# A change to a kernel

A Trainium2 kernel in raw Bass. Each change is traced through the code before it is run; then its result is given, and at the end why.

## The inputs

From the reference program:

~~~python
kernel_name = 'mk_prb_d1_jaxref_r8_b3f696'
~~~

The reference program's inputs, by name, type and shape:

~~~text
L0_attn_hidden_states: float32 [16, 512, 128]
L0_attn_Wq: float32 [128, 256]
L0_attn_Wk: float32 [128, 256]
L0_attn_Wv: float32 [128, 128]
L0_attn_Wo: float32 [128, 128]
L0_ffn_gate_w: float32 [8, 128]
L0_ffn_lb_bias: float32 [8]
L0_ffn_expert_gate_w: float32 [8, 64, 128]
L0_ffn_expert_up_w: float32 [8, 64, 128]
L0_ffn_expert_down_w: float32 [8, 128, 64]
L0_ffn_shared_gate_w: float32 [128, 128]
L0_ffn_shared_up_w: float32 [128, 128]
L0_ffn_shared_down_w: float32 [128, 128]
~~~

## The kernel

This version passes the check below. Parts that the changes do not touch are left out, as marked.

~~~python
import concourse.bass as bass
from concourse import mybir
from contextlib import ExitStack
NB, S, D = 16, 512, 128
H, F, DV = 16, 16, 8
E, I = 8, 64
P = 128
NC = S // P
NT = NB * NC
GROUP = 4
NG = H // GROUP
UNITS = GROUP + 1
# ... lines 13 to 15 left out
TILES = E * I // P + 1
HID = TILES * P
PARTS = 3
Q_SLOTS = (0, 1, 2, 0, 1, 0)
K_SLOTS = (0, 0, 0, 1, 1, 2)
KROWS = F * len(Q_SLOTS)
VW = 32
LN_EPS, TOP_EPS, ATT_EPS = 1e-5, 1e-8, 1e-9
GONE = 1e30
MASKS = 2 * GROUP + 1
PAIRS, QUADS, HALVES = NB // 2, NB // 4, 2
# ... lines 27 to 35 stand in the diff
WCOLS = UP + HID
def moe_attention_program(nc, x, w_in, w_v, w_o, w_down, w_route, route_bias, out):
    fp32, bf16, fp32r, i32 = mybir.dt.float32, mybir.dt.bfloat16, mybir.dt.float32r, mybir.dt.int32
    ALU, ACT, AX = mybir.AluOpType, mybir.ActivationFunctionType, mybir.AxisListType
    ctx = ExitStack()
    with ctx:
        def sb(name, shape, dt=fp32):
            return ctx.enter_context(nc.sbuf_tensor(name, shape, dt))
        def sem(name):
            return ctx.enter_context(nc.semaphore(name))
# ... lines 46 to 50 left out
        xnT = sb("xnT", [P, NB * S])
# ... lines 52 to 57 left out
        wv_s, wo_s = sb("wv", [P, H * DV]), sb("wo", [P, D])
        wd_s = sb("wd", [P, TILES, D])
        wr_s, bias_s = sb("wr", [P, VW]), sb("route_bias_s", [P, E])
# ... lines 61 to 63 left out
        vp = sb("v_padded", [P, NC, H, VW])
# ... lines 65 to 67 left out
        den, denr, count = sb("den", [P, S // OCT]), sb("denr", [P, S // OCT]), sb("count", [P, S // OCT])
        count_i = sb("count_i", [P, S // OCT], i32)
        ones = sb("ones", [P, S])
        sil = sb("sil", [P, 2, S])
        hid = sb("hid", [P, TILES, S])
        xres, y = sb("xres", [P, NC, D]), sb("y", [P, NC, D])
        ident, ident_b = sb("ident", [P, P]), sb("ident_b", [P, P], bf16)
        expand = sb("expand", [P, TILES - 1, 2, I], bf16)
        unsel = sb("unsel", [P, NT, E])
        unsel_p = sb("unsel_p", [P, NC, P], bf16)
        unselT = sb("unselT", [P, S], bf16)
        logit = sb("logit", [P, NT, E])
        stat = sb("stat", [P, NT, 6])
        mean, var, rstd, tmp = (sb(n, [P, NT]) for n in ("mean", "var", "rstd", "tmp"))
        m1, m2, t1, sw = (sb(n, [P, NT]) for n in ("m1", "m2", "t1", "sw"))
        order = sb("order", [P, E])
        per_e, wmean = sb("per_e", [P, HALVES, 2, E]), sb("wmean", [P, 2, E])
        score, one1, one2, rt = (hid[:, n, :].rearrange("p (c e) -> p c e", e=E) for n in range(4))
        quad_logits = sil[:, 0, :]
        xn = [t[:].rearrange("p (c d) -> p c d", d=D) for t in (num, cum, rec, att)]
        ps_s = ctx.enter_context(nc.psum_tensor("ps_s", [P, 2, 1024], fp32))
        ps_av = ctx.enter_context(nc.psum_tensor("ps_av", [P, S], fp32))
        ps_x = [ctx.enter_context(nc.psum_tensor(f"ps_x{n}", [P, S], fp32)) for n in range(3)]
        (B_SEL, B_VT, B_G0, B_U0, B_G1, B_V, B_U1, B_G2, B_U2, B_G3, B_U3, B_G4, B_U4,
         B_Q0, B_K0, B_Q1, B_K1, B_OUT) = (ps_x[n % 3] for n in range(18))
        B_G, B_U, B_P = (B_G0, B_G1, B_G2, B_G3, B_G4), (B_U0, B_U1, B_U2, B_U3, B_U4), (B_Q0, B_K0, B_Q1, B_K1)
        x_in = [sem(f"x_in{g}") for g in range(len(X_GROUPS))]
        wp_in, wp_hi, wp_split, xn_pool_step, xn_pool = (sem(n) for n in (
            "wp_in", "wp_hi", "wp_split", "xn_pool_step", "xn_pool"))
        wmean_copied, quad_ps, quad_ready = sem("wmean_copied"), sem("quad_ps"), sem("quad_ready")
        rstd_ready = sem("rstd_ready")
        w_in_sem, xt_ready, xn_ready, stats_step, rstd_step = (sem(n) for n in (
            "w_in_sem", "xt_ready", "xn_ready", "stats_step", "rstd_step"))
        biased = sem("biased")
        var_ready, sqrt_ready, xnT_ready, logits_ps, logits_ready = (sem(n) for n in (
            "var_ready", "sqrt_ready", "xnT_ready", "logits_ps", "logits_ready"))
        scores_e, route_step, per_e_ready, wmean_ps, wd_ready = (sem(n) for n in (
            "scores_e", "route_step", "per_e_ready", "wmean_ps", "wd_ready"))
        consts, const_step, w_split, w_split_hi, unsel_ready = (sem(n) for n in (
            "consts", "const_step", "w_split", "w_split_hi", "unsel_ready"))
# ... lines 108 to 116 left out
        gate_ps, up_ps, silu_ready, hid_ready = sem("gate_ps"), sem("up_ps"), sem("silu_ready"), sem("hid_ready")
        v_ps, vp_ready = sem("v_ps"), sem("vp_ready")
        qk_ps, part0_ready, rest_ready, part1_ready, part2_ready = (sem(n) for n in (
            "qk_ps", "part0_ready", "rest_ready", "part1_ready", "part2_ready"))
# ... lines 121 to 125 left out
        stack_in = [sem(f"stack_in{o}") for o in range(NOCT)]
        STACK_DMAS = 9
        xres_in, sums_out, num_in, den_in, recip_out, rec_in, y_out = (sem(n) for n in (
            "xres_in", "sums_out", "num_in", "den_in", "recip_out", "rec_in", "y_out"))
        block = ctx.enter_context(nc.Block())
        def batch_cols(b):
            return bass.ds(b * S, S) if not isinstance(b, int) else slice(b * S, b * S + S)
        def tile_bank(b, t):
            if isinstance(b, int) and b == 0:
                return ps_s[:, t // 2, (t % 2) * S:(t % 2 + 1) * S]
# ... lines 136 to 141 stand in the diff
        def _(sp):
            for g, (k0, k1) in enumerate(X_GROUPS):
                sp.dma_start(xnT[:, 2 * k0 * S:2 * k1 * S].rearrange("p (k d) -> p k d", d=D),
                             x[2 * k0:2 * k1].rearrange("b (c p) d -> p (b c) d", p=P)).then_inc(x_in[g], 16)
                if g == 0:
                    sp.dma_start(w_raw[:, 0:GATE], w_in[:, 0:GATE]).then_inc(wp_in, 16)
            for dst, src in ((wr_s[:, 0:E], w_route), (bias_s[:], route_bias.partition_broadcast(P)),
                             (w_raw[:, GATE:WCOLS], w_in[:, GATE:WCOLS]), (wv_s[:], w_v), (wo_s[:], w_o),
                             (wd_s[:], w_down)):
                sp.dma_start(dst, src).then_inc(w_in_sem, 16)
            def parts_to_dram(b, o):
                sp.wait_ge(part2_ready, b * 4 + 2 * o + 2)
                sp.sem_inc(turns, 1)
                if not isinstance(b, int) or b > 0:
# ... lines 156 to 159 left out
            def stacks_from_dram(b, o):
                sp.wait_ge(parts_out[o], b * 32 + 32)
                if not isinstance(b, int) or b > 0:
# ... lines 163 to 165 left out
                row = 0
                for n in (3, 2, 1):
                    sp.dma_start(q_st[row:row + n * F, o].rearrange("p h s -> p (h s)"),
                                 q_rows[0:n * F]).then_inc(stack_in[o], 16)
                    row += n * F
# ... lines 171 to 173 left out
            def iteration(i, attend, experts, project):
# ... lines 175 to 177 left out
                if experts:
                    if not isinstance(f, int) or f > 0:
# ... lines 180 to 188 left out
                    if not isinstance(f, int) or f > 0:
# ... lines 190 to 194 left out
                    if not isinstance(f, int) or f > 0:
# ... lines 196 to 198 left out
                if project:
# ... lines 200 to 202 left out
                if experts:
# ... lines 204 to 206 left out
            parts_to_dram(0, 0)
            stacks_from_dram(0, 0)
            parts_to_dram(0, 1)
            iteration(0, True, False, True)
            iteration(1, True, True, True)
            with sp.Fori(2, NB - 1) as i:
                iteration(i, True, True, True)
            iteration(NB - 1, True, True, False)
            iteration(NB, False, True, False)
# ... lines 216 to 221 stand in the diff
            nc.gpsimd.memset(expand[:], GONE).then_inc(const_step, 1)
            nc.gpsimd.memset(vp[:], 0.0).then_inc(const_step, 1)
            nc.gpsimd.memset(unsel_p[:], 0.0).then_inc(const_step, 1)
            nc.gpsimd.memset(ones[:], 1.0).then_inc(const_step, 1)
            pool.wait_ge(const_step, 7)
            for m in (ident, ident_b):
                nc.gpsimd.affine_select(out=m[:], in_=m[:], compare_op=ALU.not_equal, fill=1.0, base=0,
                                        pattern=[[-1, P]], channel_multiplier=1).then_inc(consts, 1)
            nc.gpsimd.affine_select(out=expand[:], in_=expand[:], compare_op=ALU.is_equal, fill=0.0, base=0,
                                    pattern=[[-2, TILES - 1], [-1, 2], [0, I]], channel_multiplier=1).then_inc(consts, 1)
            nc.gpsimd.memset(vp[:, :, :, DV:DV + 1], 1.0).then_inc(consts, 1)
            nc.gpsimd.iota(order[:], pattern=[[-1, E]], base=E, channel_multiplier=0,
                           allow_small_or_imprecise_dtypes=True).then_inc(consts, 1)
            nc.gpsimd.iota(count_i[:], pattern=[[1, S // OCT]], base=0, channel_multiplier=S // OCT).then_inc(consts, 1)
# ... lines 236 to 248 left out
                    nc.gpsimd.affine_select(out=v, in_=v, pattern=[[0, GROUP], [1, P]], **keep).then_inc(masked, 1)
            def choose(b):
                if not isinstance(b, int) or b > 0:
                    pool.wait_ge(selT_ps, b)
                    pool.sem_inc(turns, 1)
                chunks = bass.ds(b * NC, NC) if not isinstance(b, int) else slice(b * NC, b * NC + NC)
                nc.gpsimd.tensor_copy(unsel_p[:, :, 0:E], unsel[:, chunks, :]).then_inc(unsel_p_ready, 1)
            def normalise(k):
                pool.wait_ge(rstd_ready, group_of(k) + 1)
# ... lines 258 to 270 stand in the diff
            nc.gpsimd.tensor_copy(w_hi[:, cols], w_raw[:, cols]).then_inc(w_split_hi, 1)
            pool.wait_ge(w_split_hi, 1)
            nc.gpsimd.tensor_tensor(w_lo[:, cols], w_raw[:, cols], w_hi[:, cols].bitcast(fp32),
                                    ALU.subtract).then_inc(w_split, 1)
            def iteration(i):
                for u in range(SLOTS):
                    mask(i, u)
                    if u == SLOTS // 2:
                        choose(i)
            for k in range(*X_GROUPS[1]):
                normalise(k)
            for u in range(SLOTS):
                mask(0, u)
                for k in range(*X_GROUPS[2]):
                    if PAIR_SLOT[k] == u + 2:
                        normalise(k)
            pool.wait_ge(unsel_ready, HALVES)
            choose(0)
            with pool.Fori(1, NB) as i:
                iteration(i)
        @block.scalar
        def _(act):
            def root(g):
                rows = slice(2 * NC * X_GROUPS[g][0], 2 * NC * X_GROUPS[g][1])
                act.wait_ge(var_ready, g + 1)
                nc.scalar.activation(tmp[:, rows], var[:, rows], ACT.Sqrt).then_inc(sqrt_ready, 1)
            def transposed(k):
                for b in (2 * k, 2 * k + 1):
                    act.wait_ge(xt_ready, b + 1)
                    nc.scalar.activation(xnT[:, batch_cols(b)], ps_x[b % 2][:], ACT.Copy).then_inc(xnT_ready, 1)
# ... lines 301 to 303 left out
            def logits_out(q):
                act.wait_ge(logits_ps, q + 1)
                nc.scalar.activation(
                    logit[:, 4 * q * NC:4 * (q + 1) * NC, :].rearrange("p (b c) e -> p c b e", c=NC),
                    ps_x[2][:].rearrange("p (c b w) -> p c b w", b=4, w=VW)[:, :, :, 0:E], ACT.Copy).then_inc(logits_ready, 1)
            def sigmoids(h):
                rows = slice(h * NT // HALVES, (h + 1) * NT // HALVES)
                act.wait_ge(biased, h + 1)
                nc.scalar.activation(score[:, rows, :], logit[:, rows, :], ACT.Sigmoid).then_inc(scores_e, 1)
            def square(b, u):
                g, j = divmod(u, UNITS)
                act.wait_ge(scores_ready, b * SLOTS + u + 1)
                if j == 0 and not (isinstance(b, int) and b == 0 and g < 2):
# ... lines 317 to 319 left out
            def sums_out_of_psum(b, g):
                act.wait_ge(av_ready, b * NG + g + 1)
                if g == 0 and not (isinstance(b, int) and b == 0):
                    act.wait_ge(sums_out, b * (16 * GROUP))
                nc.scalar.activation(raw[:, g, :], ps_av[:], ACT.Copy).then_inc(raw_ready, 1)
            def silu(b, j):
                act.wait_ge(gate_ps, b * TILES + j + 1)
                if j >= 2:
                    act.wait_ge(hid_ready, b * TILES + j - 1)
                elif not (isinstance(b, int) and b == 0):
                    act.wait_ge(hid_ready, b * TILES)
                nc.scalar.activation(sil[:, j % 2, :], B_G[j][:], ACT.Silu).then_inc(silu_ready, 1)
            def part0(b, t):
                act.wait_ge(qk_ps, b * 4 + t + 1)
                if not (isinstance(b, int) and b == 0):
                    act.wait_ge(parts_out[t // 2], b * 32)
                nc.scalar.activation(qk_parts[:, t, 0, :], tile_bank(b, t), ACT.Copy).then_inc(part0_ready, 1)
            def v_out(b):
                act.wait_ge(v_ps, b + 1)
                if not (isinstance(b, int) and b == 0):
                    act.wait_ge(av_ready, b * NG)
                else:
                    act.wait_ge(consts, 6)
                nc.scalar.activation(vp[:].rearrange("p c h w -> p (c h) w")[:, :, 0:DV],
                                     B_V[:].rearrange("p (k d) -> p k d", d=DV), ACT.Copy).then_inc(vp_ready, 1)
# ... lines 345 to 351 stand in the diff
                    if first:
                        for q, slot in enumerate(LOGIT_SLOT):
                            if u == slot:
                                quad_out(q)
                            if u == slot + 1:
                                logits_out(q)
                        if u in PAIR_SLOT:
                            transposed(PAIR_SLOT.index(u))
                        for g, slot in ROOT_SLOT.items():
                            if u == slot:
                                root(g)
                        if u in SIGMOID_SLOT:
                            sigmoids(SIGMOID_SLOT.index(u))
                    if u == 0 and experts:
                        act.wait_ge(selT_ps, f + 1)
                        nc.scalar.activation(unselT[:], B_SEL[:], ACT.Copy).then_inc(selT_ready, 1)
                    if experts and u in (1, 3, 5, 7, 9):
                        silu(f, (u - 1) // 2)
                    if u == 4 and experts:
                        sums_out_of_psum(f, NG - 1)
                    if u == (V_SLOT if first else 4) and attend:
                        v_out(i)
                    if attend and u in (9, 14, 19):
# ... lines 375 to 382 stand in the diff
                part0(0, t)
            root(1)
            iteration(0, True, False, True)
            act.wait_ge(logits_ps, QUADS)
            nc.scalar.activation(sil[:, 0, 0:1], ones[:, 0:1], ACT.Silu).then_inc(table_ready, 1)
            iteration(1, True, True, True)
            with act.Fori(2, NB - 1) as i:
                iteration(i, True, True, True)
            iteration(NB - 1, True, True, False)
            iteration(NB, False, True, False)
        @block.vector
        def _(dve):
            steps = {}
            def step(ins, s):
                steps[s.name] = steps.get(s.name, 0) + 1
                ins.then_inc(s, 1)
                dve.wait_ge(s, steps[s.name])
            def split_weights(cols, hi_sem, lo_sem):
                nc.vector.tensor_copy(w_hi[:, cols], w_raw[:, cols]).then_inc(hi_sem, 1)
                dve.wait_ge(hi_sem, 1)
                nc.vector.tensor_tensor(w_lo[:, cols], w_raw[:, cols], w_hi[:, cols].bitcast(fp32),
                                        ALU.subtract).then_inc(lo_sem, 1)
            def statistics(k):
                for c in range(k * 2 * NC, (k + 1) * 2 * NC):
                    nc.vector.bn_stats(stat[:, c, :], xnT[:, c * D:(c + 1) * D]).then_inc(stats_step, 1)
            def mean_and_rstd(g):
                r = slice(2 * NC * X_GROUPS[g][0], 2 * NC * X_GROUPS[g][1])
                dve.wait_ge(stats_step, r.stop)
                nc.vector.tensor_tensor(m1[:, r], stat[:, r, 1], stat[:, r, 4], ALU.subtract).then_inc(rstd_step, 1)
                nc.vector.tensor_tensor(m2[:, r], stat[:, r, 2], stat[:, r, 5], ALU.add).then_inc(rstd_step, 1)
                nc.vector.tensor_tensor(mean[:, r], stat[:, r, 1], stat[:, r, 4], ALU.add).then_inc(rstd_step, 1)
                steps[rstd_step.name] = steps.get(rstd_step.name, 0) + 3
                dve.wait_ge(rstd_step, steps[rstd_step.name])
                step(nc.vector.scalar_tensor_tensor(m1[:, r], m1[:, r], 0.25, m1[:, r], ALU.mult, ALU.mult), rstd_step)
                step(nc.vector.scalar_tensor_tensor(var[:, r], m2[:, r], 1.0 / D, m1[:, r], ALU.mult, ALU.add), rstd_step)
                nc.vector.tensor_scalar(var[:, r], var[:, r], LN_EPS, None, ALU.add).then_inc(var_ready, 1)
                step(nc.vector.tensor_scalar(mean[:, r], mean[:, r], 0.5, None, ALU.mult), rstd_step)
                dve.wait_ge(sqrt_ready, g + 1)
                step(nc.vector.reciprocal(rstd[:, r], tmp[:, r]), rstd_step)
                step(nc.vector.tensor_tensor(t1[:, r], rstd[:, r], rstd[:, r], ALU.mult), rstd_step)
                step(nc.vector.scalar_tensor_tensor(t1[:, r], t1[:, r], -0.5, var[:, r], ALU.mult, ALU.mult), rstd_step)
                nc.vector.scalar_tensor_tensor(rstd[:, r], t1[:, r], 1.5, rstd[:, r], ALU.add,
                                               ALU.mult).then_inc(rstd_ready, 1)
                dve.wait_ge(rstd_ready, g + 1)
            def normalise(k):
# ... lines 428 to 434 stand in the diff
            def split_x(b, hi, lo, hi_sem, lo_sem):
                nc.vector.tensor_scalar(hi[:], xnT[:, batch_cols(b)], 1.0, None, ALU.mult).then_inc(hi_sem, 1)
                dve.wait_ge(hi_sem, b + 1)
                nc.vector.tensor_tensor(lo[:], xnT[:, batch_cols(b)], hi[:].bitcast(fp32),
                                        ALU.subtract).then_inc(lo_sem, 1)
            def split_tile(b, t):
                r = rest[:, t % 2, :]
                dve.wait_ge(part0_ready, b * 4 + t + 1)
                if t >= 2:
                    dve.wait_ge(part2_ready, b * 4 + t - 1)
                elif not (isinstance(b, int) and b == 0):
                    dve.wait_ge(part2_ready, b * 4 + t - 1)
                nc.vector.tensor_tensor(r, tile_bank(b, t), qk_parts[:, t, 0, :], ALU.subtract).then_inc(rest_ready, 1)
                dve.wait_ge(rest_ready, b * 4 + t + 1)
                nc.vector.tensor_copy(qk_parts[:, t, 1, :], r).then_inc(part1_ready, 1)
                dve.wait_ge(part1_ready, b * 4 + t + 1)
                nc.vector.tensor_tensor(qk_parts[:, t, 2, :], r, qk_parts[:, t, 1, :],
                                        ALU.subtract).then_inc(part2_ready, 1)
            def hidden(b, j):
                dve.wait_ge(up_ps, b * TILES + j + 1)
                dve.wait_ge(silu_ready, b * TILES + j + 1)
                if j == 0 and not (isinstance(b, int) and b == 0):
                    dve.wait_ge(out_ps, b)
                nc.vector.tensor_tensor(hid[:, j, :], B_U[j][:], sil[:, j % 2, :], ALU.mult).then_inc(hid_ready, 1)
            def copy_xv(b):
                if not isinstance(b, int) or b > 0:
                    dve.wait_ge(v_ps, b)
                nc.vector.tensor_scalar(xv[:], xnT[:, batch_cols(b)], 1.0, None, ALU.mult).then_inc(xv_ready, 1)
            def add_route_bias(h):
                dve.wait_ge(logits_ready, (h + 1) * QUADS // HALVES)
                rows = slice(h * NT // HALVES, (h + 1) * NT // HALVES)
                nc.vector.tensor_tensor(logit[:, rows, :], logit[:, rows, :],
                                        bias_s[:].unsqueeze(1).to_broadcast([P, NT // HALVES, E]),
                                        ALU.add).then_inc(biased, 1)
            def routing(h):
                dve.wait_ge(scores_e, h + 1)
                dve.wait_ge(consts, 6)
                rows = slice(h * NT // HALVES, (h + 1) * NT // HALVES)
# ... lines 473 to 479 stand in the diff
                    step(nc.vector.tensor_reduce(m, sc, AX.X, ALU.max), route_step)
                    step(nc.vector.tensor_tensor(r, sc, b3(m), ALU.is_equal), route_step)
                    step(nc.vector.tensor_tensor(r, r, o, ALU.mult), route_step)
                    step(nc.vector.tensor_reduce(top, r, AX.X, ALU.max), route_step)
                    step(nc.vector.tensor_tensor(one, r, b3(top), ALU.is_equal), route_step)
                best(best1, first_one)
                step(nc.vector.scalar_tensor_tensor(sc, first_one, -4.0, sc, ALU.mult, ALU.add), route_step)
# ... lines 487 to 492 stand in the diff
                step(nc.vector.tensor_tensor(best1, best1, total, ALU.mult), route_step)
                step(nc.vector.tensor_tensor(best2, best2, total, ALU.mult), route_step)
                step(nc.vector.tensor_tensor(first_one, first_one, b3(best1), ALU.mult), route_step)
                step(nc.vector.tensor_tensor(second_one, second_one, b3(best2), ALU.mult), route_step)
                step(nc.vector.tensor_tensor(r, first_one, second_one, ALU.add), route_step)
                nc.vector.tensor_reduce(per_e[:, h, 0, :], r.rearrange("p c e -> p e c"), AX.X,
# ... lines 499 to 505 stand in the diff
                step(nc.vector.tensor_tensor(wmean[:, 0, :], wmean[:, 0, :], wmean[:, 1, :], ALU.mult), route_step)
                dve.wait_ge(w_in_sem, 16 * 6)
                for e in range(E):
                    r = slice(I * (e % 2), I * (e % 2) + I)
                    nc.vector.tensor_scalar(wd_s[r, e // 2, :], wd_s[r, e // 2, :], wmean[r, 0, e:e + 1], None,
                                            ALU.mult).then_inc(wd_ready, 1)
                step(nc.vector.tensor_single_scalar(count_i[:], count_i[:], S - 1, ALU.bitwise_and), route_step)
                step(nc.vector.tensor_copy(count[:], count_i[:]), route_step)
                step(nc.vector.tensor_scalar(count[:], count[:], 1.0, None, ALU.add), route_step)
            def prepare_group(g):
                dve.wait_ge(x_in[g], 16)
                for k in range(*X_GROUPS[g]):
                    statistics(k)
                if g == 2:
                    add_route_bias(0)
# ... lines 521 to 537 stand in the diff
                        dve.wait_ge(recip_out, f * 16)
                    nc.vector.scalar_tensor_tensor(den[:], den[:], 2 * ATT_EPS, count[:], ALU.add,
                                                   ALU.add).then_inc(den_sum, 1)
                    dve.wait_ge(den_sum, f + 1)
                    nc.vector.reciprocal(denr[:], den[:]).then_inc(recip_ready, 1)
                    hidden(f, 4)
                if attend:
                    if experts:
                        dve.wait_ge(up_ps, f * TILES + TILES)
                    split_x(i, xa_hi, xa_lo, xa_hi_ready, xa_ready)
# ... lines 548 to 555 stand in the diff
                    dve.wait_ge(cum_ready, f + 1)
                    nc.vector.tensor_tensor(cum[:], num[:], cum[:], ALU.add).then_inc(num_sum, 1)
                    dve.wait_ge(num_sum, f + 1)
                    dve.wait_ge(rec_in, f * (16 * DV) + 16 * DV)
                    if not isinstance(f, int) or f > 0:
                        dve.wait_ge(out_ps, f)
                    nc.vector.tensor_tensor(att[:], cum[:], rec[:], ALU.mult).then_inc(att_ready, 1)
                if project:
                    split_tile(n, 2)
                    split_tile(n, 3)
                    if not experts:
                        add_route_bias(1)
                    copy_xv(n)
                if not experts:
                    routing(1)
                if experts:
                    dve.wait_ge(out_ps, f + 1)
                    dve.wait_ge(xres_in, f * 16 + 16)
                    if not isinstance(f, int) or f > 0:
                        dve.wait_ge(y_out, f * 16)
                    nc.vector.tensor_tensor(y[:], B_OUT[:].rearrange("p (c d) -> p c d", d=D), xres[:],
                                            ALU.add).then_inc(y_ready, 1)
            dve.wait_ge(x_in[0], 16)
            statistics(0)
            mean_and_rstd(0)
            normalise(0)
            dve.wait_ge(wp_in, 16)
            split_weights(slice(0, GATE), wp_hi, wp_split)
            dve.wait_ge(xnT_ready, 1)
            split_x(0, xb_hi, xb_lo, xb_hi_ready, xb_ready)
            copy_xv(0)
            for t in range(4):
                split_tile(0, t)
            prepare_group(1)
            iteration(0, True, False, True)
            iteration(1, True, True, True)
            with dve.Fori(2, NB - 1) as i:
                iteration(i, True, True, True)
            iteration(NB - 1, True, True, False)
            iteration(NB, False, True, False)
        @block.tensor
        def _(pe):
            pe.wait_ge(consts, 6)
            def transpose_pair(k):
# ... lines 600 to 607 stand in the diff
            def routing_logits(q):
                pe.wait_ge(xnT_ready, 4 * q + 4)
                if q == 0:
                    pe.wait_ge(w_in_sem, 16 * 6)
                else:
                    pe.wait_ge(logits_ready, q)
                for j in range(4):
                    last = nc.tensor.matmul(ps_x[2][32 * j:32 * j + VW, :], wr_s[:], xnT[:, batch_cols(4 * q + j)],
                                            start=True, stop=True)
                last.then_inc(quad_ps, 1)
            def transpose_logits(q):
                pe.wait_ge(quad_ready, q + 1)
                for c in range(NC):
                    last = nc.tensor.transpose(ps_x[2][:, c * P:(c + 1) * P], quad_logits[:, c * P:(c + 1) * P], ident[:])
                last.then_inc(logits_ps, 1)
# ... lines 623 to 630 left out
            def scores(b, u):
                g, j = divmod(u, UNITS)
                o = g // 2
                if not (isinstance(b, int) and b == 0 and u < 2):
# ... lines 635 to 642 left out
                if j < GROUP:
                    chunk(g * GROUP + j, 0, ps[:, 0:512])
                    chunk(g * GROUP + j, 1, ps[:, 512:896])
                    last = chunk(g * GROUP + j, 3, ps[:, 896:1024])
                else:
                    for jj in range(GROUP):
                        last = chunk(g * GROUP + jj, 2, ps[:, jj * 256:(jj + 1) * 256])
                last.then_inc(scores_ready, 1)
            AV = ((0, 0, 512), (1, 512, 896), (3, 896, 1024), (2, None, None))
            def weighted(b, g, n):
                key, lo, hi = AV[n]
                if n == 0:
                    pe.wait_ge(masked, b * (NG * MASKS) + (g + 1) * MASKS)
                    if not (isinstance(b, int) and b == 0 and g == 0):
                        pe.wait_ge(raw_ready, b * NG + g)
                    if g == 0:
                        pe.wait_ge(vp_ready, b + 1)
                for j in range(GROUP):
                    w = wts[:, g % 2, j, lo:hi] if key != 2 else wts[:, g % 2, GROUP, j * 256:(j + 1) * 256]
                    last = nc.tensor.matmul(ps_av[32 * j:32 * j + VW, key * P:S], vp[:, key, g * GROUP + j, :], w,
                                            start=(n == 0), stop=(n == 3))
                if n == 3:
                    last.then_inc(av_ready, 1)
            def gate(b, j):
                last = three(B_G[j][:], GATE + j * P, xa_hi, xa_lo, stop=(j == TILES - 1))
                if j < TILES - 1:
                    if j == 0:
                        pe.wait_ge(selT_ready, b + 1)
                    last = nc.tensor.matmul(B_G[j][:], expand[:, j].rearrange("p a i -> p (a i)"), unselT[:],
                                            start=False, stop=True)
                last.then_inc(gate_ps, 1)
            def up(b, j):
                three(B_U[j][:], UP + j * P, xa_hi, xa_lo).then_inc(up_ps, 1)
            def down_chunk(b, c):
                tok = slice(c * P, (c + 1) * P)
                for j in range(TILES):
                    nc.tensor.matmul(B_OUT[:, tok], hid[:, j, tok], wd_s[:, j, :], start=(c == 0 and j == 0),
                                     stop=False, skip_group_check=True)
            def attention_out(b):
                pe.wait_ge(att_ready, b + 1)
                for c in range(NC):
                    tok = slice(c * P, (c + 1) * P)
                    last = nc.tensor.matmul(B_OUT[:, tok], att[:, tok], wo_s[:], start=False, stop=(c == NC - 1),
                                            skip_group_check=True)
                last.then_inc(out_ps, 1)
# ... lines 688 to 694 stand in the diff
                        scores(i, u)
                    if j > 0:
                        if g == 0 and experts:
                            weighted(f, NG - 1, j - 1)
                        elif g > 0 and attend:
                            weighted(i, g - 1, j - 1)
                    if experts:
                        if u == 0:
                            pe.wait_ge(unsel_p_ready, f + 1)
                            if final:
                                pe.wait_ge(hid_ready, f * TILES)
                            else:
                                pe.wait_ge(rest_ready, i * 4 + 3)
                            for c in range(NC):
                                last = nc.tensor.matmul(B_SEL[:, c * P:(c + 1) * P], unsel_p[:, c, :], ident_b[:],
                                                        start=True, stop=True)
                            last.then_inc(selT_ps, 1)
                            pe.wait_ge(xa_ready, f + 1)
                            if not final:
                                pe.wait_ge(rest_ready, i * 4 + 4)
                            three(B_VT[:], WV, xa_hi, xa_lo).then_inc(vt_ps, 1)
# ... lines 716 to 732 stand in the diff
                            gate(f, 1)
                    if first:
# ... lines 735 to 745 stand in the diff
                            pe.wait_ge(logits_ready, 2)
                        else:
                            pe.wait_ge(silu_ready, f * TILES + 1)
                        pe.wait_ge(xv_ready, i + 1)
                        for c in range(NC):
                            last = nc.tensor.matmul(B_V[:, c * P:(c + 1) * P], xv[:, c * P:(c + 1) * P], wv_s[:],
                                                    start=True, stop=True)
                        last.then_inc(v_ps, 1)
                    if experts:
                        if u == 5:
                            pe.wait_ge(hid_ready, f * TILES + 1)
                            up(f, 1)
                            pe.wait_ge(silu_ready, f * TILES + 2)
                            gate(f, 2)
                        if u == 6:
                            if attend:
                                pe.wait_ge(vp_ready, i + 1)
                            else:
                                pe.wait_ge(silu_ready, f * TILES + 1)
                            up(f, 2)
                        if u == 7:
                            pe.wait_ge(hid_ready, f * TILES + 2)
                            gate(f, 3)
                        if u == 8:
                            pe.wait_ge(silu_ready, f * TILES + 3)
                            up(f, 3)
                        if u == 9:
                            pe.wait_ge(hid_ready, f * TILES + 3)
                            gate(f, 4)
# ... lines 775 to 795 stand in the diff
                    if experts and u >= 15 and u < 15 + NC:
                        if u == 15:
                            if project:
                                pe.wait_ge(rest_ready, n * 4 + 2)
                            if second:
                                pe.wait_ge(wd_ready, E)
                            pe.wait_ge(hid_ready, f * TILES + TILES)
                        down_chunk(f, u - 15)
                    if experts and u == SLOTS - 1:
# ... lines 805 to 810 left out
            pe.wait_ge(rest_ready, 4)
            iteration(0, True, False, True)
            iteration(1, True, True, True)
            with pe.Fori(2, NB - 1) as i:
                iteration(i, True, True, True)
            iteration(NB - 1, True, True, False)
            iteration(NB, False, True, False)
def _layouts(v):
    import numpy as np
    a = {k: np.asarray(x) for k, x in v.items()}
    gate = np.concatenate([a['L0_ffn_expert_gate_w'].reshape(E * I, D), a['L0_ffn_shared_gate_w']]).T
    up = np.concatenate([a['L0_ffn_expert_up_w'].reshape(E * I, D), a['L0_ffn_shared_up_w']]).T
    qk = [a[n].reshape(D, NOCT, OCT, F).transpose(0, 1, 3, 2).reshape(D, H * F) for n in ('L0_attn_Wq', 'L0_attn_Wk')]
    wv = a['L0_attn_Wv'].reshape(D, NG, GROUP, DV).transpose(0, 3, 2, 1).reshape(D, H * DV)
    wo = a['L0_attn_Wo'].reshape(NG, GROUP, DV, D).transpose(2, 1, 0, 3).reshape(H * DV, D)
    down = np.concatenate([a['L0_ffn_expert_down_w'].transpose(0, 2, 1).reshape(E * I, D), a['L0_ffn_shared_down_w'].T])
    return {
# ... lines 828 to 831 left out
        'w_down': down.reshape(TILES, P, D).transpose(1, 0, 2),
# ... lines 833 to 835 left out
def kernel(**inputs):
# ... lines 837 to 846 left out
    out = nc.dram_tensor("out", (NB, S, D), _mybir.dt.float32, kind="ExternalOutput").ap()
# ... lines 848 to 850 left out
~~~

## The check

Each version is built for the chip and then run in the instruction-level simulator with its race detector on. The run must end, and the outputs must be finite and agree with the reference within bounds. A version can fail by a data race, a semaphore race, a deadlock, NaN or inf, wrong values, a read of memory that it has not written, or a refusal by the build. The simulator fills memory that was never written with NaN and refuses most reads of bytes that still belong to an earlier tile.

## Change 1, to the kernel above

~~~diff
--- before.py
+++ after.py
@@ -27,9 +27,10 @@
 X_GROUPS = ((0, 1), (1, 4), (4, PAIRS))
 PAIR_SLOT = (None, 0, 1, 2, 8, 9, 10, 11)
 LOGIT_SLOT = (1, 3, 10, 12)
-V_SLOT, PROJECT_SLOT = 5, 13
-ROOT_SLOT = {2: 7}
-SIGMOID_SLOT = (8, 17)
+V_SLOT, PROJECT_SLOTS = 5, (6, 7, 13, 14)
+ROOT_SLOT = {2: 5}
+SIGMOID_SLOT = (8, 15)
+POOL_CHUNKS = (1, 1, 2)
 WQ, WK, WV = 0, H * F, 2 * H * F
 GATE = WV + H * DV
 UP = GATE + HID
@@ -136,6 +137,9 @@
             return B_P[t][:]
         def group_of(k):
             return next(g for g, (k0, k1) in enumerate(X_GROUPS) if k0 <= k < k1)
+        def normalised(b, by_pool):
+            counts = [POOL_CHUNKS[group_of(a // 2)] for a in range(b + 1)]
+            return sum(n if by_pool else NC - n for n in counts)
         def rows_of(t, b):
             return t[bass.ds(b, 1)].rearrange("a (c p) d -> p (a c) d", p=P)
         @block.sync
@@ -216,6 +220,11 @@
             sp.wait_ge(y_out, 16 * NB)
         @block.gpsimd
         def _(pool):
+            steps = {}
+            def step(ins, s):
+                steps[s.name] = steps.get(s.name, 0) + 1
+                ins.then_inc(s, 1)
+                pool.wait_ge(s, steps[s.name])
             nc.gpsimd.memset(wr_s[:, E:VW], 0.0).then_inc(const_step, 1)
             nc.gpsimd.memset(ident[:], 0.0).then_inc(const_step, 1)
             nc.gpsimd.memset(ident_b[:], 0.0).then_inc(const_step, 1)
@@ -258,13 +267,13 @@
                 if k >= 2:
                     pool.wait_ge(xt_ready, 2 * (k - 1))
                 for b in (2 * k, 2 * k + 1):
-                    row = b * NC + NC - 1
-                    to = xn[b % 4][:, NC - 1, :]
-                    nc.gpsimd.tensor_tensor(to, xnT[:, row * D:row * D + D], mean[:, row:row + 1].to_broadcast([P, D]),
-                                            ALU.subtract).then_inc(xn_pool_step, 1)
-                    pool.wait_ge(xn_pool_step, b + 1)
-                    nc.gpsimd.tensor_tensor(to, to, rstd[:, row:row + 1].to_broadcast([P, D]),
-                                            ALU.mult).then_inc(xn_pool, 1)
+                    for c in range(NC - POOL_CHUNKS[group_of(k)], NC):
+                        row = b * NC + c
+                        to = xn[b % 4][:, c, :]
+                        step(nc.gpsimd.tensor_tensor(to, xnT[:, row * D:row * D + D],
+                                                     mean[:, row:row + 1].to_broadcast([P, D]), ALU.subtract), xn_pool_step)
+                        nc.gpsimd.tensor_tensor(to, to, rstd[:, row:row + 1].to_broadcast([P, D]),
+                                                ALU.mult).then_inc(xn_pool, 1)
             normalise(0)
             pool.wait_ge(w_in_sem, 16 * 6)
             cols = slice(GATE, WCOLS)
@@ -345,7 +354,7 @@
             def iteration(i, attend, experts, project):
                 f, n = i - 1, i + 1
                 first = isinstance(i, int) and i == 0
-                project_slot = PROJECT_SLOT if first else 11
+                project_slots = PROJECT_SLOTS if first else (11, 12, 13, 14)
                 for u in range(SLOTS):
                     if attend:
                         square(i, u)
@@ -375,8 +384,8 @@
                         if first and u == 9:
                             act.wait_ge(w_split, 1)
                         sums_out_of_psum(i, u // UNITS - 1)
-                    if project and project_slot <= u < project_slot + 4:
-                        part0(n, u - project_slot)
+                    if project and u in project_slots:
+                        part0(n, project_slots.index(u))
             root(0)
             transposed(0)
             for t in range(4):
@@ -428,7 +437,7 @@
                 if k >= 2:
                     dve.wait_ge(xt_ready, 2 * (k - 1))
                 for b in (2 * k, 2 * k + 1):
-                    for c in range(NC - 1):
+                    for c in range(NC - POOL_CHUNKS[group_of(k)]):
                         row = b * NC + c
                         nc.vector.tensor_scalar(xn[b % 4][:, c, :], xnT[:, row * D:row * D + D], mean[:, row:row + 1],
                                                 rstd[:, row:row + 1], ALU.subtract, ALU.mult).then_inc(xn_ready, 1)
@@ -473,7 +482,7 @@
                 wide = [P, NT // HALVES, E]
                 o = order[:].unsqueeze(1).to_broadcast(wide)
                 sc, first_one, second_one, r = (t[:, rows, :] for t in (score, one1, one2, rt))
-                best1, best2, top, total = (t[:, rows] for t in (m1, m2, t1, sw))
+                best1, best2, top = (t[:, rows] for t in (m1, m2, t1))
                 def b3(t):
                     return t.unsqueeze(2).to_broadcast(wide)
                 def best(m, one):
@@ -487,6 +496,12 @@
                 best(best2, second_one)
                 step(nc.vector.tensor_tensor(r, first_one, second_one, ALU.add), route_step)
                 nc.vector.tensor_scalar(unsel[:, rows, :], r, -1.0, None, ALU.add).then_inc(unsel_ready, 1)
+            def route_weights(h):
+                rows = slice(h * NT // HALVES, (h + 1) * NT // HALVES)
+                first_one, second_one, r = (t[:, rows, :] for t in (one1, one2, rt))
+                best1, best2, total = (t[:, rows] for t in (m1, m2, sw))
+                def b3(t):
+                    return t.unsqueeze(2).to_broadcast([P, NT // HALVES, E])
                 step(nc.vector.tensor_reduce(per_e[:, h, 1, :], r.rearrange("p c e -> p e c"), AX.X, ALU.add), route_step)
                 step(nc.vector.scalar_tensor_tensor(total, best1, TOP_EPS, best2, ALU.add, ALU.add), route_step)
                 step(nc.vector.reciprocal(total, total), route_step)
@@ -499,7 +514,7 @@
                                         ALU.add).then_inc(per_e_ready, 1)
             def mean_weights():
                 dve.wait_ge(wmean_ps, 1)
-                nc.vector.tensor_copy(wmean[:], B_SEL[:, 0:2 * E].rearrange("p (a e) -> p a e", a=2)).then_inc(wmean_copied, 1)
+                nc.vector.tensor_copy(wmean[:], B_Q1[:, 0:2 * E].rearrange("p (a e) -> p a e", a=2)).then_inc(wmean_copied, 1)
                 dve.wait_ge(wmean_copied, 1)
                 step(nc.vector.tensor_scalar(wmean[:, 1, :], wmean[:, 1, :], 1.0, None, ALU.max), route_step)
                 step(nc.vector.reciprocal(wmean[:, 1, :], wmean[:, 1, :]), route_step)
@@ -521,17 +536,21 @@
                 mean_and_rstd(g)
                 for k in range(*X_GROUPS[g]):
                     normalise(k)
+                    if k == X_GROUPS[2][0]:
+                        split_tile(1, 0)
+                        split_tile(1, 1)
             def iteration(i, attend, experts, project):
                 f, n = i - 1, i + 1
+                second = isinstance(i, int) and i == 1
                 if project:
                     dve.wait_ge(qk_ps, n * 4)
                     split_x(n, xb_hi, xb_lo, xb_hi_ready, xb_ready)
                 if experts:
                     dve.wait_ge(vt_ps, f + 1)
                     nc.vector.tensor_tensor_scan(cum[:], ones[:], B_VT[:], 0.0, ALU.mult, ALU.add).then_inc(cum_ready, 1)
-                    if isinstance(i, int) and i == 1:
-                        mean_weights()
                     for j in range(4):
+                        if second and j < HALVES:
+                            route_weights(j)
                         hidden(f, j)
                     dve.wait_ge(den_in, f * 16 + 16)
                     if not isinstance(f, int) or f > 0:
@@ -548,8 +567,10 @@
                 if not experts:
                     prepare_group(2)
                     routing(0)
-                if project:
+                if project and experts:
                     split_tile(n, 0)
+                    if second:
+                        mean_weights()
                     split_tile(n, 1)
                 if experts:
                     dve.wait_ge(num_in, f * 16 + 16)
@@ -600,8 +621,8 @@
                 if k >= 1:
                     pe.wait_ge(xnT_ready, 2 * k)
                 for b in (2 * k, 2 * k + 1):
-                    pe.wait_ge(xn_ready, b * (NC - 1) + NC - 1)
-                    pe.wait_ge(xn_pool, b + 1)
+                    pe.wait_ge(xn_ready, normalised(b, False))
+                    pe.wait_ge(xn_pool, normalised(b, True))
                     for c in range(NC):
                         last = nc.tensor.transpose(ps_x[b % 2][:, c * P:(c + 1) * P], xn[b % 4][:, c, :], ident[:])
                     last.then_inc(xt_ready, 1)
@@ -688,7 +709,7 @@
             def iteration(i, attend, experts, project):
                 f, n = i - 1, i + 1
                 first, second, final = (isinstance(i, int) and i == k for k in (0, 1, NB))
-                project_slot = PROJECT_SLOT if first else 11
+                project_slots = PROJECT_SLOTS if first else (11, 12, 13, 14)
                 for u in range(SLOTS):
                     g, j = divmod(u, UNITS)
                     if attend:
@@ -716,17 +737,8 @@
                         if u == 1:
                             pe.wait_ge(y_ready, f)
                             gate(f, 0)
-                            if second:
-                                pe.wait_ge(per_e_ready, HALVES)
-                                for h in range(HALVES):
-                                    last = nc.tensor.matmul(B_SEL[:, 0:2 * E], ones[:, 0:P],
-                                                            per_e[:, h].rearrange("p a e -> p (a e)"),
-                                                            start=(h == 0), stop=(h == HALVES - 1))
-                                last.then_inc(wmean_ps, 1)
                         if u == 2:
                             pe.wait_ge(selT_ready, f + 1)
-                            if second:
-                                pe.wait_ge(wmean_copied, 1)
                             up(f, 0)
                         if u == 3:
                             pe.wait_ge(cum_ready, f + 1)
@@ -735,11 +747,13 @@
                         for q, slot in enumerate(LOGIT_SLOT):
                             if u == slot:
                                 if q == 2:
-                                    pe.wait_ge(vp_ready, 1)
+                                    pe.wait_ge(rest_ready, 4 + 2)
                                 routing_logits(q)
                             if u == slot + 1:
                                 transpose_logits(q)
                         if u in PAIR_SLOT:
+                            if PAIR_SLOT.index(u) == X_GROUPS[2][0]:
+                                pe.wait_ge(rest_ready, 4 + 1)
                             transpose_pair(PAIR_SLOT.index(u))
                     if u == (V_SLOT if first else 4) and attend:
                         if first:
@@ -775,21 +789,34 @@
                         if u == 10:
                             pe.wait_ge(silu_ready, f * TILES + 4)
                             up(f, 4)
-                    if project and project_slot <= u < project_slot + 4:
-                        t = u - project_slot
+                    if project and u in project_slots:
+                        t = project_slots.index(u)
+                        if t == 1 and second:
+                            pe.wait_ge(per_e_ready, HALVES)
+                            pe.wait_ge(hid_ready, TILES)
+                            for h in range(HALVES):
+                                last = nc.tensor.matmul(B_Q1[:, 0:2 * E], ones[:, 0:P],
+                                                        per_e[:, h].rearrange("p a e -> p (a e)"),
+                                                        start=(h == 0), stop=(h == HALVES - 1))
+                            last.then_inc(wmean_ps, 1)
                         if t == 0:
                             pe.wait_ge(xb_ready, n + 1)
                             if experts:
                                 pe.wait_ge(hid_ready, f * TILES + 4)
                             else:
-                                pe.wait_ge(xnT_ready, NB)
+                                pe.wait_ge(xnT_ready, 2 * X_GROUPS[1][1])
                         if t == 1:
                             if experts:
                                 pe.wait_ge(silu_ready, f * TILES + 5)
                             else:
-                                pe.wait_ge(logits_ready, QUADS)
-                        if t == 2 and experts:
-                            pe.wait_ge(hid_ready, f * TILES + 5)
+                                pe.wait_ge(vp_ready, 1)
+                        if t == 2:
+                            if experts:
+                                pe.wait_ge(hid_ready, f * TILES + 5)
+                                if second:
+                                    pe.wait_ge(wmean_copied, 1)
+                            else:
+                                pe.wait_ge(xnT_ready, NB)
                         if t == 3:
                             pe.wait_ge(rest_ready, n * 4 + 1)
                         project_tile(n, t)
~~~

### Trace

1. Hunks in order.
- Constants: `PROJECT_SLOTS` (6, 7, 13, 14), root of group 2 at slot 5, second sigmoid at slot 15, `POOL_CHUNKS` (1, 1, 2).
- `normalised(b, by_pool)`: semaphore thresholds for `xn_ready` and `xn_pool`.
- Pool: a `step` helper; `normalise` loops over chunks and steps `xn_pool_step`.
- Scalar: `project_slots`, `part0(n, index)`.
- Vector: `normalise` leaves chunks to Pool; `routing` splits off `route_weights`; `mean_weights` reads `B_Q1`; `prepare_group` gains `split_tile(1, 0)` and `split_tile(1, 1)`; `iteration` moves the weights.
- Tensor: `transpose_pair` thresholds, the mean matmul moved to `B_Q1`, new waits around logits, transposes and projection.

2. Banks. The tuple of 18 names maps by n % 3: B_SEL 0, B_VT 1, B_G0 2, B_U0 0, B_G1 1, B_V 2, B_U1 0, B_G2 1, B_U2 2, B_G3 0, B_U3 1, B_G4 2, B_U4 0, B_Q0 1, B_K0 2, B_Q1 0, B_K1 1, B_OUT 2. Thus B_P is banks 1, 2, 0, 1. Transposes use banks 0 and 1, logits bank 2.

3. Counts. Groups: k=0; k=1..3; k=4..7. For b=0..7 Pool does one chunk and Vector three; for b=8..15 two each. `normalised(8, True)` = 8+2 = 10 and `normalised(8, False)` = 24+2 = 26. Pool increments `xn_pool` once per chunk, Vector `xn_ready` once per chunk, in b order. The last values are 24 and 40, matching. `xn_pool_step` reaches 24 through `step`, each wait equal to the count so far. Pool's multiply therefore follows its own subtract. Chunk ranges are 3 or 2..3 on Pool, 0..2 or 0..1 on Vector: complete and disjoint.

4. Order for k=4. Vector normalises k=4 and then runs `split_tile(1, 0)` and `split_tile(1, 1)`. These wait for `part0_ready` 5 and 6, hence for `qk_ps` 5 and 6 from the tensor queue at slots 6 and 7. Could tensor at slots 6 or 7 need something Vector only does later? At first iteration, t=0 waits `xb_ready` n+1 = 2. Vector issues `split_x(1, ...)` at the start of `iteration(0)` after `dve.wait_ge(qk_ps, n * 4)` = 4, before `prepare_group(2)`. The wait `xnT_ready` 2 * X_GROUPS[1][1] = 8 needs pairs 0..3. `PAIR_SLOT` puts pairs 1, 2, 3 at slots 0, 1, 2, and group 1 is prepared before iteration 0. Reachable.

5. Slot 6 also needs bank 1 free. Pair 3 wrote bank 1 (b=7); `xnT_ready` 8 says Scalar copied it. t=0 writes bank 1: closed. Slot 7, t=1 writes bank 2; `pe.wait_ge(vp_ready, 1)` covers B_V, bank 2, written at slot 5. V itself follows logits q=1 (slots 3 and 4) by the wait `logits_ready` 2. Scalar's `v_out(0)` is at u=5, and needs `consts` 6. Closed.

6. Scalar's `root(2)` now sits at u=5, before part0 at u=6. `root(2)` waits `var_ready` 3, which Vector reaches in `prepare_group(2)` after `add_route_bias(0)`. That waits `logits_ready` 2; Scalar does `logits_out(1)` at u=4. The scalar order is u=0..4 then root at 5, and the variance needs `x_in[2]` only. Vector's `mean_and_rstd(2)` waits `sqrt_ready` 3, supplied by root at 5. Then `v_out` at 5 needs `v_ps` 1, which needs `xv_ready` 1, given by the `copy_xv(0)` in the prologue. In the first iteration `copy_xv(n)` comes after. At u=5 the square waits `scores_ready` 6, with mask work on Pool.

7. Does Pool block? Pool after `mask(0, u)` does `normalise(k)` when `PAIR_SLOT[k] == u + 2`: k=4 after mask 6, k=5 after mask 7, k=6 after 8, k=7 after 9. `normalise(4)` waits `rstd_ready` 3, given by Vector after root at 5, and `xt_ready` 2*(k-1)=6, met at slot 1..2. k=5 waits `xt_ready` 8. k=6 waits `xt_ready` 10, which is pair 4 at tensor slot 8. Vector normalise(6) also waits 10.

8. Tensor at slot 8: `pe.wait_ge(rest_ready, 4 + 1)`, then pair 4 writes banks 0 and 1. Bank 1 holds t=0 of batch 1; it is read by Scalar's part0 and Vector's rest subtraction. Since `rest_ready` 5 follows the part0 wait, both reads are finished. Vector reaches split_tile(1, 0) right after normalise(4), waiting `part0_ready` 5 (Scalar u=6). No dependence on slot 8. `split_tile(1, 1)` waits `part0_ready` 6 at scalar u=7, from tensor slot 7. Scalar at u=7 has square(0, 7), which waits on scores 8, issued at the top of tensor slot 7. Closed.

9. `split_tile(1, 0)` passes b=1, t<2: waits `part2_ready` 1*4+0-1 = 3 and then 4, already given. `part0(1, t)` waits `parts_out[0]` 32, from `parts_to_dram(0, 0)`, run in the prologue on sync. Are those DMAs held by a later action? Lines 156 to 159 are left out; for b=0 the guard `if ... b > 0` skips the wait under it. Before, part0(1, 0) waited the same value at a later slot. Slot 14's part0(1, 3) waits `parts_out[1]` 32, again prologue. For b=1, `parts_to_dram(1, 0)` waits `part2_ready` 6 (1*4+0+2), unchanged.

10. Does `xb_hi` survive? t=2 and 3 run at slots 13 and 14; `split_x(2)` waits `qk_ps` 8. Good. Projection t=2 at 13 waits `xnT_ready` 16, transposes at slots 8..11: bank 0 after b=14. t=3 at 14 writes bank 1, `rest_ready` 5 plus `xnT_ready` 16 in queue order.

11. Bank 2 in first iteration: routing_logits q=2 at slot 10 waits `rest_ready` 6, which frees bank 2 from tile t=1 (Scalar and Vector both read). Also `logits_ready` 2. q=3 at 12 waits `logits_ready` 3. `xnT_ready` 4q+4 = 12 for q=2 at slot 10: pair 5 (b up to 11) is at slot 9. q=3 at 12 needs 16: pair 7 at 11. Scalar transposed at the same slots. Good.

12. End of iteration 0: Vector's `split_tile(1, 2)` and 3 need part0 at scalar u=13 and 14, then `add_route_bias(1)`, which needs `logits_ready` 4 at u=13. Sigmoid 1 at scalar u=15 waits `biased` 2. Chain: scalar 13, 14, then Vector splits, bias, sigmoid 15. But Vector first runs `routing(0)`, waiting `scores_e` 1 (scalar u=8, `biased` 1 done in prepare_group start). Scalar u=8 comes after tensor slot 8 at most. Closed. Is Scalar at 15 blocked on something needing itself? No.
 Scratch: score, one1, one2 and rt live in `hid`; sigmoid 1 writes rows 32..63 of score, disjoint from routing(0). `quad_logits` is `sil[:, 0, :]`.

13. Now iteration 1: does `hidden` overwrite `hid` before `route_weights` has read it? score = hid 0, one1 = hid 1, one2 = hid 2, rt = hid 3. The Vector order is `route_weights(0)`, `hidden(0, 0)`, `route_weights(1)`, `hidden(0, 1)`, `hidden(0, 2)`, `hidden(0, 3)`. `route_weights` reads one1, one2, rt for rows of h, plus m1, m2, sw; not score. `hidden(0, 0)` writes hid 0 only. Route 1 finishes reading one1 before `hidden(0, 1)`, except its last unstepped reduce, which reads `r`, hid 3.

14. That last tensor_reduce increments `per_e_ready` with no wait. hid 3 is written by `hidden(0, 3)`, two instructions later on Vector. Does a detector order WAR on the same engine? The in-between `hidden(0, 1)` and `hidden(0, 2)` separate them; the Trainium skill says the next DVE op does not start until the pipe empties, a start gap that suffices for write-after-read of finished input. Could rt in route_weights(0) conflict? It writes rt rows of h=0 after routing(1) wrote rows of h=1: disjoint. In `routing(h)`, `unsel` reads r unstepped, then `route_weights(0)` writes r much later. For h=1 the first `step` of `route_weights(0)` waits `route_step` beyond; another read of r by reduce stepped. The Vector queue is in order, per the skill strict FIFO, and `route_weights` waits `route_step` before its write, so the read precedes. Closed.

15. RAW: `per_e[:, h, 1]` written stepped, `[:, h, 0]` with `per_e_ready`. Tensor waits `per_e_ready` 2. m1, m2 values: routing(1) writes only rows 32..63, so best1 of half 0 survives. `t1` was the `top` scratch; `sw` is separate. `first_one`, `second_one` of half 0 survive in hid until iteration 1; hid gets no write by `hidden` in iteration 0. Inside routing(h=1), `first_one` rows differ. Good. `unsel_ready` still counts 2, and Pool's choose(0) waits it.

16. The mean matmul in B_Q1, bank 0. `project_slots.index(u)` t=1, u=12, in iteration 1; it waits `per_e_ready` 2 and `hid_ready` TILES = 5. Bank 0 last held B_U4, written at slot 10, read by hidden(0, 4), the fifth. Vector reaches `hidden(f, 4)` after `den_in` 16, issued by sync. Does the den path need tensor slot 12 or later? `den_in` depends on `raw` sums, with group 3 at scalar u=4. Previously t=2 waited the same `hid_ready` 5 one slot later, so no new kind of dependence on tensor past slot 12 except slot 12 itself: scores(1, 12) are issued at the slot top, weighted likewise. The sums behind `den_in` need only f's data. Reachable.

17. Then t=1 proceeds to bank 2 (B_K0) under `silu_ready` 5. Slot 13, t=2 waits `wmean_copied` 1. Vector: after `split_x(1)`, `split_tile(2, 0)`, then `mean_weights()`, then `split_tile(2, 1)`. split_tile(2, 0) needs scalar part0 at u=11, from tensor slot 11; `mean_weights` waits `wmean_ps` 1, tensor slot 12. Could scalar at u=11 depend? No. `part0(2, 0)` waits `parts_out[0]` 64, sync independent of tensor slot 13 as before. `mean_weights` copies bank 0, then `wmean_copied`; t=2 writes bank 0 after. The matmul result rows: `ones` [P, P] lhsT gives all partitions. Write order of `wd_ready` 8 precedes slot 15's wait; Vector mean_weights needs nothing from slot 15.

18. Bank 0 previously: `B_SEL` wait `wmean_copied` before up(f, 0) is removed, and no mean matmul now uses that spot; up(0, 0) waits `selT_ready`. In iteration 1 u=0, B_SEL waits `rest_ready` i*4+3 = 7, tile t=2 in bank 0: good. B_VT waits rest 8: bank 1. gate(f, 0), bank 2: `rest_ready` 6 long past, but B_V/logits q=3 read by Scalar; `pe.wait_ge(y_ready, f)` is 0. logits_out(3) is bank 2, last use at scalar u=13. Previously t=1's wait `logits_ready` 4 covered that and rest 6 covered gate 0. Now what orders gate(0, 0) after logits_out(3)? Vector's `add_route_bias(1)` waits `logits_ready` 4; routing(1) needs sigmoids; `unsel_ready` 2 leads to Pool's choose(0), `unsel_p_ready` 1, on which tensor waits at u=0. Hence gate(0, 0) follows transitively.

19. Silu scratch: `sil[:, 0, :]` as quad_logits, read by tensor transpose q=3 at slot 13, before silu(0, 0). `act.wait_ge(logits_ps, QUADS)` covers it. Sync wait on xnT: split_x(1) reads xnT cols of batch 1, written earlier (`qk_ps` 4 only); the Vector wait on `xnT_ready` for batch 1 is not in this order, but `xb_ready`'s source predates. Is batch 1 copied? Tensor's `transpose_pair(0)` and Scalar's `transposed(0)` put batch 1 before part0(0, t), whose `part0_ready` Vector awaited. Closed. copy_xv(1) likewise.

20. Pool `xn[b % 4]` reuse: buffers num, cum, rec, att; k=6 waits `xt_ready` 10, batches 8, 9 transposed. b=12 uses slot 0, last b=8. Good. Vector and Pool both wait it. Pool's mean read: `rstd_ready` 3 follows mean's step. Operand types match the former ones.

21. Weighing: no cycle, uncovered bank or count mismatch appears. The riskiest access is the mean matmul into bank 0 between B_U4 and B_Q1, closed by `hid_ready` TILES before and `wmean_copied` after. Next is gate(0, 0) over the logits bank, closed through `unsel_p_ready`. The forecast is a pass.

Verdict before the run: it passes the check (chance of passing: 82 in 100).

### Result

The version read memory that it had not written, or went out of bounds.

~~~text
RuntimeError: Attempt to read data for sbuf tensor count (id: 32) accessed memory that's uninitialized
~~~

## Trying a fix

The message says that a read of the SBUF tensor `count` met bytes never written; its id 32 is only the tensor's number. Apart from its own in-place add, `count` is read, among the printed lines, by the `scalar_tensor_tensor` into `den`. It is filled by the last three steps of `mean_weights()`. Before the change that function ran in iteration 1 ahead of the `hidden` calls. The change calls it after `split_tile(n, 0)`, but Vector reaches the `den` instruction between `hidden(f, 3)` and `hidden(f, 4)`, earlier in the same iteration. A repair must fill `count` before that read. Moving all of `mean_weights()` back would block on `wmean_ps`, whose matmul waits `hid_ready` 5. The three steps need only `count_i`, covered by `consts` 6 in `routing`, so they alone go first. The other products, `wmean` and `wd_s`, have no earlier printed reader.

~~~diff
--- before.py
+++ after.py
@@ -525,4 +525,5 @@
                     nc.vector.tensor_scalar(wd_s[r, e // 2, :], wd_s[r, e // 2, :], wmean[r, 0, e:e + 1], None,
                                             ALU.mult).then_inc(wd_ready, 1)
+            def token_counts():
                 step(nc.vector.tensor_single_scalar(count_i[:], count_i[:], S - 1, ALU.bitwise_and), route_step)
                 step(nc.vector.tensor_copy(count[:], count_i[:]), route_step)
@@ -549,4 +550,6 @@
                     dve.wait_ge(vt_ps, f + 1)
                     nc.vector.tensor_tensor_scan(cum[:], ones[:], B_VT[:], 0.0, ALU.mult, ALU.add).then_inc(cum_ready, 1)
+                    if second:
+                        token_counts()
                     for j in range(4):
                         if second and j < HALVES:
~~~

`token_counts()` runs once, in iteration 1, and each of its three steps waits its own `route_step` count, so `count` is complete before `den` reads it. The Python counter follows issue order, so later thresholds stay right. No new wait on another engine enters. What remains is a fault hidden behind this read: the mean matmul in bank 0, or the unstepped reduce that reads `hid` 3 before `hidden(0, 3)`. Both appear ordered through `wmean_copied` and `hid_ready`, so a pass is likely. Chance of passing: 87 in 100.

The patched version passed the check.

The run confirms that `count` is filled before its first read and that no further fault appears; the patched version was not run on a chip. The patch cures the fault. It keeps the later `mean_weights()` and every other part of the change, and adds no wait on another engine. Its price is three stepped instructions on the Vector queue ahead of `route_weights(0)` and `hidden(0, 0)`.

## Why change 1 failed

A buffer has to be written before its first reader in program order, also where the writer is side work in a helper called for something else. The stated check gives this rule. In the passing kernel `mean_weights()` stood before the `hidden` loop of iteration 1, ahead of the `den` instruction on the same Vector queue, and that position, with the `route_step` waits inside the call, protected the read. By the code a chip would be harmed too (not run): batch 0's denominators would take whatever bytes `count` held.

The trace in hindsight. The miss lies in steps 16 and 17, which followed the moved mean work only as a bank, semaphore and `wd_ready` question. Step 17 said "Vector mean_weights needs nothing from slot 15" and asked what the call waits for, never what its later position withholds from readers. Step 16 went to the den path and named `hidden(f, 4)`, which stands just after the instruction reading `count[:]` and the reciprocal of `den`, yet asked only whether `den_in` could be reached. Listing each buffer written by the moved call (`wmean`, `wd_s`, `count_i`, `count`) against its first reader would have shown the inversion.

Step 14 also claimed too much for the pipeline gap. The Trainium skill's Vector engine page adds that "A next op that is not held starts earlier", so that gap alone is not a fence. It also placed `hidden(0, 3)` two instructions after the reduce, where it is the third, behind `hidden(0, 1)` and `hidden(0, 2)`. The order comes from a chain instead: `gate(f, 3)` waits `hid_ready` 2, its `gate_ps` leads to `silu_ready` 4, and `hidden(0, 3)` waits for that. The patched version keeps these lines and passed. The bank and semaphore counts in steps 3 to 11 hold on recount.

To carry over. When a call to a helper is moved later, list every buffer the whole helper writes, including side work at its end, and check that each first reader in program order still comes after it.
